# A change to a kernel

A Trainium2 kernel in raw Bass. Each change is traced through the code before it is run; then its result is given, and at the end why.

## The inputs

From the reference program:

~~~python
kernel_name = 'mk_prb_d2_jaxref_r8_3534d8'
~~~

The reference program's inputs, by name, type and shape:

~~~text
L0_attn_inputs: float32 [8, 1024, 128]
L0_attn_key_param_tokens: float32 [512, 128]
L0_attn_value_param_tokens: float32 [512, 128]
L0_ffn_norm_scale: float32 [128]
L0_ffn_wg: float32 [128, 16]
L0_ffn_bg: float32 [16]
L0_ffn_w1: float32 [16, 128, 256]
L0_ffn_b1: float32 [16, 256]
L0_ffn_w2: float32 [16, 128, 128]
L0_ffn_b2: float32 [16, 128]
L1_attn_Wq: float32 [128, 128]
L1_attn_Wk: float32 [128, 128]
L1_attn_Wv: float32 [128, 128]
L1_attn_Wb: float32 [128, 4]
L1_attn_conv_q_w: float32 [128, 1, 4]
L1_attn_conv_k_w: float32 [128, 1, 4]
L1_attn_conv_v_w: float32 [128, 1, 4]
L1_attn_rms_w: float32 [32]
L1_attn_Wo: float32 [128, 128]
L1_ffn_w_gate: float32 [352, 128]
L1_ffn_w_up: float32 [352, 128]
L1_ffn_w_down: float32 [128, 352]
~~~

## The kernel

This version passes the check below. Parts that the changes do not touch are left out, as marked.

~~~python
import math
from contextlib import ExitStack
import numpy as np
import concourse.bass as bass
from concourse import mybir
F32 = mybir.dt.float32
F32R = mybir.dt.float32r
BF16 = mybir.dt.bfloat16
I32 = mybir.dt.int32
ALU = mybir.AluOpType
ACT = mybir.ActivationFunctionType
AX = mybir.AxisListType.X
P = 128
BATCH, SEQ, DIM = 8, 1024, 128
TOKENS = BATCH * SEQ
TILE = 512
SUBS = TILE // P
TILES = TOKENS // TILE
# ... lines 19 to 25 left out
HEADS, HD = 4, 32
TAPS = 4
CH = 32
# ... lines 29 to 32 left out
GROUPS = SEQ // GROUP
# ... lines 34 to 40 left out
        self.eng, self.sem, self.base, self.n = eng, sem, base, 0
# ... lines 42 to 45 left out
def wait_free(eng, sem, t, per_tile, depth=2):
    if isinstance(t, int) and t < depth:
        return
    eng.wait_ge(sem, (t - (depth - 1)) * per_tile)
def wait_landed(eng, sems, t, u, per_tile):
    eng.wait_ge(sems[u], (t // 2 + 1) * per_tile)
# ... lines 52 to 58 left out
def sweep(eng, tiles, stages, straight_steps=0):
    most = max(lag for lag, _ in stages)
    first = max(most + 2 + (most % 2), straight_steps)
    def straight(s):
        for lag, stage in stages:
            if 0 <= s - lag < tiles:
                stage(s - lag, (s - lag) % 2)
    for s in range(first):
        straight(s)
    with eng.Fori(first // 2, tiles // 2) as i:
        for u in range(2):
            for lag, stage in stages:
                stage(2 * i + (u - lag), (u - lag) % 2)
    for s in range(tiles, tiles + most):
        straight(s)
# ... lines 74 to 106 left out
def tile_of(ap, t, u):
    half = slice(GROUPS // 2 * u, GROUPS // 2 * u + GROUPS // 2)
    return ap[half, :, bass.ds(t // 2 * GROUP, GROUP)].rearrange("g p t -> p g t")
def by_group(ap):
    return ap.rearrange("p (g t) -> p g t", t=GROUP)
def broadcast_rows(ap, rows):
    return ap.rearrange("(a n) -> a n", a=1).to_broadcast([rows, ap.shape[0]])
def two_blocks_kernel(nc, x, key, value, norm_scale, wg, bg, w1, b1, w2, b2,
                      Wq, Wk, Wv, Wb, conv_q, conv_k, conv_v, rms_w, Wo, w_gate, w_up, w_down, out):
    with ExitStack() as ctx:
# ... lines 117 to 120 left out
        w = dict(
            setup_sems=[],
            late=ctx.enter_context(nc.semaphore("late_loads")),
# ... lines 124 to 147 left out
        kept = dict(
            kq=scratch("kq_scratch", [GROUPS, P, 2, BATCH * GROUP]),
# ... lines 150 to 157 left out
        def first(name, shape, dt=F32):
# ... lines 159 to 170 left out
        with ExitStack() as front:
# ... lines 172 to 175 left out
            with ExitStack() as raw:
                def until_experts(name, shape, dt=F32):
                    return raw.enter_context(nc.sbuf_tensor(name, shape, dt))
# ... lines 179 to 197 left out
def setup_pass(nc, w, x, key, norm_scale, wg, bg, b1, rms_w, Wo, w_gate, w_up, w_down):
    with ExitStack() as ctx:
        def sb(name, shape, dt=F32):
            return ctx.enter_context(nc.sbuf_tensor(name, shape, dt))
        def sem(name):
            w["setup_sems"].append(ctx.enter_context(nc.semaphore(name)))
            return w["setup_sems"][-1]
# ... lines 205 to 209 left out
        ps = [ctx.enter_context(nc.psum_tensor(f"setup_ps{i}", [P, 512], F32)) for i in range(3)]
        loaded = sem("setup_loaded")
        gpsimd_done, filled = sem("setup_gpsimd"), sem("setup_filled")
        chain_sem, turned, taken = sem("setup_chain"), sem("setup_turned"), sem("setup_taken")
# ... lines 214 to 222 left out
        def _(block):
# ... lines 224 to 248 left out
            def _(pool):
# ... lines 250 to 256 left out
                for h in range(HEADS):
                    rows = slice(HD * h, HD * h + HD)
# ... lines 259 to 351 left out
def turn_pass(nc, w, f, x, value, w1, w2, b2, Wq, Wk, Wv, Wb, conv_q, conv_k, conv_v):
    with ExitStack() as ctx:
        def sb(name, shape, dt=F32):
            return ctx.enter_context(nc.sbuf_tensor(name, shape, dt))
        def sem(name):
            w["setup_sems"].append(ctx.enter_context(nc.semaphore(name)))
            return w["setup_sems"][-1]
# ... lines 359 to 363 left out
        inv = [sb(f"inv{i}", [P, SUBS]) for i in range(2)]
# ... lines 365 to 378 left out
        ps_o = ctx.enter_context(nc.psum_tensor("first_o", [P, SUBS, DIM], F32))
# ... lines 380 to 389 left out
        def _(block):
# ... lines 391 to 406 left out
            def _(dve):
# ... lines 408 to 470 left out
                def add(t, u):
# ... lines 472 to 593 left out
def tokens_pass(nc, w, f):
    with ExitStack() as ctx:
        def sb(name, shape, dt=F32):
            return ctx.enter_context(nc.sbuf_tensor(name, shape, dt))
        def sem(name):
            return ctx.enter_context(nc.semaphore(name))
# ... lines 600 to 605 left out
        ps_o = [ctx.enter_context(nc.psum_tensor(f"tok_o{i}", [P, SUBS, DIM], F32)) for i in range(2)]
# ... lines 607 to 611 left out
        at = 2 * FFN
# ... lines 613 to 623 left out
        GATES_FROM = 4
        ROUNDS = max(MIXED_HERE + 2, GATES_FROM + TILES // 2)
        def gate_tiles(s):
            first = 2 * (s - GATES_FROM)
            return (first, first + 1) if 0 <= first < TILES else ()
        @nc_block(nc)
        def _(block):
            @block.vector
            def _(dve):
# ... lines 633 to 672 left out
                def add(n):
# ... lines 674 to 783 left out
def experts_pass(nc, w, f):
    with ExitStack() as ctx:
        def sb(name, shape, dt=F32):
            return ctx.enter_context(nc.sbuf_tensor(name, shape, dt))
        def sem(name):
            return ctx.enter_context(nc.semaphore(name))
# ... lines 790 to 850 left out
        def _(block):
# ... lines 852 to 879 left out
            def _(pe):
# ... lines 881 to 897 left out
                def down_proj(t, parity, e):
                    bank = ps_y[parity].rearrange("p j d -> p (j d)")
                    if single(e):
# ... lines 901 to 903 left out
                        pe.matmul(bank, w["w2"][:, e, :], glu_a[e % 4][:, :], start=(e == 0), stop=False,
                                  skip_group_check=True).then_inc(down, 1)
# ... lines 906 to 913 left out
                    pe.matmul(bank, w2_lo[:, i, :], hi, start=False, stop=(e == E - 1),
                              skip_group_check=True).then_inc(down_split, 1)
# ... lines 916 to 1001 left out
            def _(dve):
# ... lines 1003 to 1020 left out
                def add(t, parity):
# ... lines 1022 to 1041 left out
                def count(t):
                    dve.wait_ge(added, t + 1)
                    for j in range(SUBS):
                        at = bass.ds(SUBS * t + j, 1)
# ... lines 1046 to 1083 left out
def project_pass(nc, w, kept):
    with ExitStack() as ctx:
        def sb(name, shape, dt=F32):
            return ctx.enter_context(nc.sbuf_tensor(name, shape, dt))
        def sem(name):
            return ctx.enter_context(nc.semaphore(name))
        HIST = TAPS - 1
        NT = TILE // CH
# ... lines 1092 to 1101 left out
        silu_k, silu_v = [sb(f"silu_k{i}", [P, TILE]) for i in range(2)], [sb(f"silu_v{i}", [P, TILE]) for i in range(2)]
        tanh_b, beta = [sb(f"tanh_b{i}", [P, TILE]) for i in range(2)], [sb(f"beta{i}", [P, TILE]) for i in range(2)]
        q_rows = sb("q_rows", [P, TILE])
        k_rows = [sb(f"k_rows{i}", [P, TILE]) for i in range(2)]
        sq = [sb(f"sq{k}", [P, TILE]) for k in range(2)]
# ... lines 1107 to 1113 stand in the diff
        stats_chain, stats_ready = sem("stats3_chain"), sem("stats3_ready")
        stats_rooted, stats_shifted = sem("stats3_rooted"), sem("stats3_shifted")
# ... lines 1116 to 1120 left out
        squared, to_square, inverted = sem("squared"), sem("to_square"), sem("n_inverted")
        out_ready, stored = sem("prj_out_ready"), [sem(f"prj_stored{i}") for i in range(2)]
# ... lines 1123 to 1128 left out
        def _(block):
            @block.gpsimd
            def _(pool):
# ... lines 1132 to 1135 left out
                def heads_invert(t, u):
                    pool.wait_ge(head_chain, 4 * t + 1)
                    pool.tensor_tensor(inv[:, :], n2[:, :], w["minus_half"][:, 0:1].to_broadcast([P, NT]), ALU.pow)\
                        .then_inc(inverted, 1)
# ... lines 1140 to 1142 left out
            def _(dve):
# ... lines 1144 to 1146 left out
                def quant_max(t, u):
# ... lines 1148 to 1152 left out
                def quant_scale(t, u):
# ... lines 1154 to 1172 left out
                def quant_subtract(t, u):
                    dve.wait_ge(round_chain, 2 * t + 1)
                    x = xq[u][:, :, :].rearrange(flat)
                    dve.scalar_tensor_tensor(x, q_over[:, :], FP4_SHIFT * FP4_ONE, x, ALU.add, ALU.subtract)\
# ... lines 1177 to 1182 left out
                def heads_turn(t, u):
                    wait_sent(dve, stored, t, u, 64)
                    dve.wait_ge(squashed, 4 * t + 4)
                    if not (isinstance(t, int) and t == 0):
                        dve.wait_ge(out_ready, 2 * t)
# ... lines 1188 to 1195 stand in the diff
                    dve.wait_ge(squared, 2 * t + 1)
                    wait_free(dve, inverted, t, 1, depth=1)
                    dve.tensor_reduce(n2[:, :], sums(0), AX, ALU.add).then_inc(head_chain, 1)
                def sum_q(t, u):
                    dve.wait_ge(squared, 2 * t + 2)
                    dve.tensor_reduce(w["q_norm2"][:, bass.ds(t, 1), :].rearrange("p a n -> p (a n)"), sums(1),
                                      AX, ALU.add).then_inc(head_chain, 1)
                def divide_k(t, u):
                    dve.wait_ge(inverted, t + 1)
                    r = k_rows[u][:, :].rearrange("p (n d) -> p n d", d=HD)
                    dve.tensor_tensor(r, r, inv[:, :].unsqueeze(2).to_broadcast([P, NT, HD]), ALU.mult)\
                       .then_inc(head_chain, 1)
                def back_k(t, u):
# ... lines 1209 to 1211 left out
                    dve.tensor_tensor(kb_out[u][:, :], k_out[u][:, :], beta[u][:, :], ALU.mult)\
                       .then_inc(out_ready, 1)
                def lower_n(t, u):
                    dve.wait_ge(nT_ready, t + 1)
# ... lines 1216 to 1222 stand in the diff
            def _(act):
                for part in (nT_hi[0], nT_lo[0]):
                    act.activation(part[:, 0:HIST], w["ident"][:, 0:HIST], ACT.Copy, scale=0.0).then_inc(no_past, 1)
                def normalise(t, u):
                    if isinstance(t, int) and t == 2:
# ... lines 1228 to 1230 left out
                    for j in range(SUBS):
                        at = bass.ds(SUBS * t + j, 1)
                        act.activation(xn[u][:, j, :], acc[:, at, :].rearrange("p a d -> p (a d)"), ACT.Identity,
                                       scale=w["rs2"][:, at], bias=w["shift"][:, at]).then_inc(xn_ready, 1)
                def square(t, u):
                    for k, rows in enumerate((k_rows[u], q_rows)):
                        act.wait_ge(to_square, 2 * t + k + 1)
                        act.activation(sq[k][:, :], rows[:, :], ACT.Square).then_inc(squared, 1)
# ... lines 1239 to 1247 left out
                def keep_n(t, u):
                    act.wait_ge(n_turned, t + 1)
                    wait_free(act, convolved, t, 4)
                    act.activation(nT_hi[u][:, HIST:], ps_n[:, :], ACT.Copy).then_inc(nT_ready, 1)
# ... lines 1252 to 1282 left out
            def _(pe):
# ... lines 1284 to 1314 left out
                def betas(t, u):
                    if not (isinstance(t, int) and t == 0):
# ... lines 1317 to 1320 left out
                sweep(pe, TILES, [(1, lambda t, u: convolve(t, u, (0,))), (0, turn), (1, turn_q),
                                  (1, lambda t, u: convolve(t, u, (1, 2))), (1, betas)])
            @block.sync
            def _(sp):
                def store_q(t, u):
                    sp.wait_ge(qT_ready, t + 1)
# ... lines 1327 to 1333 stand in the diff
                      .then_inc(stored[u], 16)
                def store_query(t, u):
                    sp.wait_ge(squashed, 4 * t + 1)
                    sp.dma_start(tile_of(kept["kq"][:, :, 1, :], t, u), by_group(q_out[u][:, :]))\
                      .then_inc(query_stored[u], 16)
                sweep(sp, TILES, [(1, store_query), (1, store_q), (2, store)])
                for u in range(2):
                    sp.wait_ge(q_stored[u], 16 * TILES // 2)
                    sp.wait_ge(stored[u], 64 * TILES // 2)
                    sp.wait_ge(query_stored[u], 16 * TILES // 2)
def delta_pass(nc, w, kept):
    with ExitStack() as ctx:
        def sb(name, shape, dt=F32):
            return ctx.enter_context(nc.sbuf_tensor(name, shape, dt))
        def sem(name):
            return ctx.enter_context(nc.semaphore(name))
        def ps(name, shape):
            return ctx.enter_context(nc.psum_tensor(name, shape, F32))
        CG = GROUP // CH
        HB = BATCH // 2
        k_in = [sb(f"k_in{i}", [P, NCH, CH]) for i in range(2)]
# ... lines 1355 to 1392 stand in the diff
        def _(block):
            @block.sync
            def _(sp):
                whole = "p n t -> p (n t)"
                def load_k(g):
                    if g >= 2:
                        sp.wait_ge(grammed, QUARTERS * (g - 1))
# ... lines 1400 to 1426 stand in the diff
            def _(pool):
                fill = Chain(pool, eye_filled, 0)
# ... lines 1429 to 1443 stand in the diff
                            wait_before_product(pe, passed, gram_taken, n - 1)
                        for i in range(8):
                            for rows in heads():
# ... lines 1447 to 1506 stand in the diff
                    for quarter in quarters:
                        act.wait_ge(grammed, QUARTERS * g + quarter + 1)
                        act.activation(lt[:, :, 8 * quarter:8 * quarter + 8].rearrange("p c n -> p n c"),
                                       ps_g[quarter % 2][:, :, 0, :], ACT.Copy).then_inc(lt_copied, 1)
# ... lines 1511 to 1542 stand in the diff
            def _(dve):
                def take_gram(g, quarter):
                    if quarter == 0 and g >= 4:
                        dve.wait_ge(out_done, STEPS * (g - 3))
                    part = slice(8 * quarter, 8 * quarter + 8)
                    dve.wait_ge(lt_copied, QUARTERS * g + quarter + 1)
                    dve.tensor_tensor(ak[g % 4][:, 0, part, :], ps_g[quarter % 2][:, :, 1, :],
                                      w["upper"][:, 1, :].unsqueeze(1).to_broadcast([P, 8, CH]), ALU.mult)\
# ... lines 1551 to 1557 stand in the diff
                def multiply(g, j):
# ... lines 1559 to 1571 stand in the diff
                        multiply(g, j)
                    for g, j in columns:
                        subtract(g, j)
                def turn_t(g):
# ... lines 1576 to 1629 stand in the diff
                    take_gram(0, quarter)
                turn_gram(0)
# ... lines 1632 to 1642 stand in the diff
def finish_pass(nc, w, kept, out):
    with ExitStack() as ctx:
        def sb(name, shape, dt=F32):
            return ctx.enter_context(nc.sbuf_tensor(name, shape, dt))
        def sem(name):
            return ctx.enter_context(nc.semaphore(name))
        def ps(name, shape):
            return ctx.enter_context(nc.psum_tensor(name, shape, F32))
        NT = TILE // CH
        NB = FFN // FP4
        o_in = [sb(f"o_in{i}", [P, TILE]) for i in range(2)]
        x_in = [sb(f"x_in{i}", [P, TILE]) for i in range(2)]
        rows, sq = sb("o_rows", [P, TILE]), sb("o_sq", [P, TILE])
        m2, inv = sb("o_m2", [P, NT]), sb("o_inv", [P, NT])
# ... lines 1657 to 1665 left out
        ps_u = [[ps(f"fin_{a}{i}", [P, 512]) for i in range(2)] for a in "gu"]
        ps_h = [ps(f"fin_h{c}", [P, TILE]) for c in range(3)]
# ... lines 1668 to 1674 stand in the diff
        h_chain, h_ready, h_turned, h_copied = sem("h_chain"), sem("h_ready"), sem("h_turned"), sem("h_copied")
        down, final, stored = sem("ffn_down"), sem("final"), [sem(f"fin_stored{i}") for i in range(2)]
# ... lines 1677 to 1683 left out
        def _(block):
            @block.gpsimd
# ... lines 1686 to 1699 stand in the diff
                def store(t, u):
                    sp.wait_ge(final, t + 1)
                    sp.dma_start(out.rearrange("b s d -> (b s) d").rearrange("(j p) d -> p j d", p=P)
                                 [:, bass.ds(SUBS * t, SUBS), :], result[u][:, :, :]).then_inc(stored[u], 16)
                sweep(sp, TILES, [(0, load), (2, store)])
                for u in range(2):
                    sp.wait_ge(stored[u], 16 * TILES // 2)
            @block.tensor
            def _(pe):
                def up_proj(t, u, subtiles):
                    wait_landed(pe, x_loaded, t, u, 16)
                    for j in subtiles:
                        for a, read, done in ((0, silued, gate_up), (1, up_copied, up)):
                            if not (isinstance(t, int) and t == 0 and j < 2):
# ... lines 1714 to 1725 left out
                def project(t, u):
                    pe.wait_ge(o_ready, t + 1)
# ... lines 1728 to 1730 left out
                    for j in range(SUBS):
# ... lines 1732 to 1735 left out
                        for c, (at, n) in enumerate(FCH):
# ... lines 1737 to 1739 left out
                sweep(pe, TILES, [(2, turn_h), (0, lambda t, u: up_proj(t, u, (0, 1))), (2, project),
                                  (0, lambda t, u: up_proj(t, u, (2, 3)))])
            @block.scalar
            def _(act):
                def silu(t, u, subtiles):
                    wait_free(act, joined, t, 1)
                    for j in subtiles:
                        act.wait_ge(gate_up, SUBS * t + j + 1)
                        act.activation(gated[u][:, j, :], ps_u[0][j % 2][:, 0:FFN], ACT.Silu).then_inc(silued, 1)
# ... lines 1749 to 1756 stand in the diff
                        if c == 0 and not (isinstance(t, int) and t == 0):
                            act.wait_ge(down, t)
                        act.activation(hT[c][0:n, :], ps_h[c][0:n, :], ACT.Copy).then_inc(h_copied, 1)
                def size_h(t, u):
                    for h in range(2):
                        act.wait_ge(h_scaled, 2 * t + h + 1)
                        if not (isinstance(t, int) and t == 0):
# ... lines 1764 to 1768 left out
                def finish(t, u):
                    act.wait_ge(down, t + 1)
                    wait_sent(act, stored, t, u, 16)
                    act.activation(result[u][:, :, :], ps_f[:, :, :], ACT.Copy).then_inc(final, 1)
                act.wait_ge(c_set, 1)
                sweep(act, TILES, [(1, square_o), (2, copy_h), (0, lambda t, u: silu(t, u, (0, 1))),
# ... lines 1775 to 1801 stand in the diff
                    wait_free(dve, h_turned, t, 3)
                    dve.wait_ge(silued, SUBS * (t + 1))
# ... lines 1804 to 1807 left out
                spread = lambda a, h: a.rearrange("p (j g) -> p j g", j=SUBS)[:, 2 * h:2 * h + 2, :].unsqueeze(3)\
                                       .to_broadcast([P, 2, NB, FP4])
                def max_h(t, u):
                    dve.wait_ge(joined, t + 1)
                    if not (isinstance(t, int) and t == 0):
# ... lines 1813 to 1815 left out
                def scale_h(t, u):
# ... lines 1817 to 1838 left out
                def subtract_h(h):
                    def stage(t, u):
                        dve.wait_ge(round_chain, 4 * t + 1 + h)
                        x = half(hid[u], h)
                        dve.scalar_tensor_tensor(x, half(over, h), FP4_SHIFT * FP4_ONE, x, ALU.add, ALU.subtract)\
                           .then_inc(round_chain, 1)
                    return stage
                def multiply_h(h):
                    def stage(t, u):
                        dve.wait_ge(round_chain, 4 * t + 3 + h)
                        dve.wait_ge(h_chain, 4 * t + 4)
# ... lines 1850 to 1856 stand in the diff
_INS = ["L0_attn_inputs", "L0_attn_key_param_tokens", "L0_attn_value_param_tokens", "L0_ffn_norm_scale", "L0_ffn_wg",
        "L0_ffn_bg", "L0_ffn_w1", "L0_ffn_b1", "L0_ffn_w2", "L0_ffn_b2", "L1_attn_Wq", "L1_attn_Wk", "L1_attn_Wv",
# ... lines 1859 to 1873 left out
~~~

## The check

Each version is built for the chip and then run in the instruction-level simulator with its race detector on. The run must end, and the outputs must be finite and agree with the reference within bounds. A version can fail by a data race, a semaphore race, a deadlock, NaN or inf, wrong values, a read of memory that it has not written, or a refusal by the build. The simulator fills memory that was never written with NaN and refuses most reads of bytes that still belong to an earlier tile.

## Change 1, to the kernel above

~~~diff
--- before.py
+++ after.py
@@ -1107,7 +1107,8 @@
         n2, inv = sb("n2", [P, NT]), sb("inv_n", [P, NT])
         k_out = [sb(f"k_out{i}", [P, TILE]) for i in range(2)]
         kb_out, q_out = [sb(f"kb_out{i}", [P, TILE]) for i in range(2)], [sb(f"q_out{i}", [P, TILE]) for i in range(2)]
-        v_out = [sb(f"v_out{i}", [P, TILE]) for i in range(2)]
+        v_cols, v_rows = sb("v_cols", [P, TILE]), [sb(f"v_rows{i}", [P, TILE]) for i in range(2)]
+        v_weighed = sem("v_weighed")
         ps_n = ctx.enter_context(nc.psum_tensor("prj_n", [P, TILE], F32))
         ps_q = ctx.enter_context(nc.psum_tensor("prj_q", [P, TILE], F32))
         ps_k = [ctx.enter_context(nc.psum_tensor(f"prj_{i}", [P, TILE], F32)) for i in range(4)]
@@ -1188,8 +1189,11 @@
                     dve.transpose(k_rows[u][:, :], silu_k[u][:, :]).then_inc(to_square, 1)
                     dve.transpose(q_rows[:, :], q_out[u][:, :]).then_inc(to_square, 1)
                     dve.wait_ge(beta_ready, t + 1)
-                    dve.tensor_tensor(v_out[u][:, :], silu_v[u][:, :], beta[u][:, :], ALU.mult)\
-                       .then_inc(out_ready, 1)
+                    dve.tensor_tensor(v_cols[:, :], silu_v[u][:, :], beta[u][:, :], ALU.mult)\
+                       .then_inc(v_weighed, 1)
+                def turn_v(t, u):
+                    dve.wait_ge(v_weighed, t + 1)
+                    dve.transpose(v_rows[u][:, :], v_cols[:, :]).then_inc(out_ready, 1)
                 def sums(k):
                     return sq[k][:, :].rearrange("p (n d) -> p n d", d=HD)
                 def sum_k(t, u):
@@ -1216,7 +1220,7 @@
                     wait_free(dve, convolved, t, 4)
                     dve.tensor_tensor(nT_lo[u][:, HIST:], ps_n[:, :], nT_hi[u][:, HIST:], ALU.subtract)\
                        .then_inc(nT_lo_ready, 1)
-                sweep(dve, TILES, [(2, heads_turn), (0, quant_max), (2, sum_k), (0, quant_scale), (2, sum_q),
+                sweep(dve, TILES, [(2, heads_turn), (0, quant_max), (2, turn_v), (2, sum_k), (0, quant_scale), (2, sum_q),
                                    (0, quant_invert), (0, quant_divide), (0, lower_n), (0, quant_add),
                                    (0, quant_subtract), (0, quant_multiply), (2, divide_k), (2, back_k)])
             @block.scalar
@@ -1327,7 +1331,7 @@
                     sp.dma_start(kept["xq"][:, bass.ds(TILE * t, TILE)], qT[u][:, :]).then_inc(q_stored[u], 16)
                 def store(t, u):
                     sp.wait_ge(out_ready, 2 * t + 2)
-                    sp.dma_start(tile_of(kept["v"], t, u), by_group(v_out[u][:, :])).then_inc(stored[u], 16)
+                    sp.dma_start(tile_of(kept["v"], t, u), by_group(v_rows[u][:, :])).then_inc(stored[u], 16)
                     sp.dma_start(tile_of(kept["k"], t, u), by_group(k_out[u][:, :])).then_inc(stored[u], 16)
                     sp.dma_start(tile_of(kept["kr"], t, u), by_group(k_rows[u][:, :])).then_inc(stored[u], 16)
                     sp.dma_start(tile_of(kept["kq"][:, :, 0, :], t, u), by_group(kb_out[u][:, :]))\
@@ -1355,38 +1359,35 @@
         kq_in = [sb(f"kq_in{i}", [P, 2, NCH, CH]) for i in range(4)]
         v_in = [sb(f"v_in{i}", [P, NCH, CH]) for i in range(2)]
         lt = sb("lt", [P, CH, NCH])
-        lower = [sb(f"lower{i}", [P, CH, CH]) for i in range(2)]
-        tinv = [sb(f"tinv{i}", [P, CH, CH]) for i in range(2)]
+        lower = [sb(f"lower{i}", [P, CH, CH]) for i in range(3)]
+        tinv = [sb(f"tinv{i}", [P, CH, CH]) for i in range(3)]
         prod = [sb(f"solve_prod{i}", [P, CH, CH]) for i in range(2)]
         tt = [sb(f"tt{i}", [P, NCH, CH]) for i in range(2)]
         ak = [sb(f"ak{i}", [P, 2, NCH, CH]) for i in range(4)]
         o_buf = [sb(f"o_buf{i}", [P, NCH, CH]) for i in range(2)]
-        S = [sb(f"S{h}", [P, HB, HD]) for h in range(2)]
         ST = [sb(f"ST{h}", [P, HB, HD]) for h in range(2)]
-        rT = [sb(f"rT{h}", [P, HB, CH]) for h in range(2)]
-        r = [sb(f"r{h}", [P, HB, CH]) for h in range(2)]
+        r = [sb(f"r{h}", [P, HB, HD]) for h in range(2)]
         mid = [sb(f"mid{h}", [P, HB, HD]) for h in range(2)]
         ps_g = [ps(f"dl_g{i}", [P, 8, 2, CH]) for i in range(2)]
-        ps_s = [ps(f"dl_s{h}", [P, HB, 128]) for h in range(2)]
-        ps_m = [ps(f"dl_m{h}", [P, HB, CH]) for h in range(2)]
-        idle_in, ps_idle, idle_set = sb("idle_in", [P, 512], BF16), ps("dl_idle", [P, 512]), sem("idle_set")
+        ps_rm = [ps(f"dl_rm{h}", [P, 2, 2 * HB, HD]) for h in range(2)]
+        ps_r = [ps_rm[h][:, 0, 0:HB, :] for h in range(2)]
+        ps_m = [ps_rm[h][:, 1, 0:HB, :] for h in range(2)]
+        ps_o = [ps(f"dl_o{h}", [P, 4 * HB, HD]) for h in range(2)]
+        ps_st = ps("dl_st", [P, 4, HB, HD])
         k_loaded, v_loaded = [sem(f"dl_k_loaded{i}") for i in range(2)], [sem(f"dl_v_loaded{i}") for i in range(2)]
+        kr_loaded = [sem(f"dl_kr_loaded{i}") for i in range(2)]
         grammed, gram_taken, lt_copied = sem("grammed"), sem("gram_taken"), sem("lt_copied")
         l_turned, eyed, solve = sem("l_turned"), sem("eyed"), [sem(f"solve{i}") for i in range(2)]
         t_ready, zeroed, passed = sem("t_ready"), sem("dl_zeroed"), sem("dl_passed")
-        read_s, rt_ready, r_ready = sem("read_s"), sem("rt_ready"), sem("r_ready")
-        mid_done, mid_ready, out_done = sem("mid_done"), sem("mid_ready"), sem("out_done")
-        s_added, st_ready, o_copied, o_stored = sem("s_added"), sem("st_ready"), sem("o_copied"), [sem(f"o_stored{i}") for i in range(2)]
+        read_k, read_q, r_ready = sem("read_k"), sem("read_q"), sem("r_ready")
+        mid_done, mid_ready, st_done, out_done = sem("mid_done"), sem("mid_ready"), sem("st_done"), sem("out_done")
+        st_ready, o_copied, o_stored = sem("st_ready"), sem("o_copied"), [sem(f"o_stored{i}") for i in range(2)]
         eye, eye_filled = sb("eye", [P, CH, CH]), sem("eye_filled")
         STEPS = 2 * CG
         QUARTERS = 4
-        HALF = 11
+        HALF = 15
         SOLVE = 2 * (CH - 1)
-        ALONE_AT = {1: 3, 2: 1, 5: 3, 6: 1, 7: 1}
-        TAKE_AT = {1: 0, 3: 1, 5: 2, 7: 3}
-        PAIRS_AT = {9: 4, 10: 1, 11: 1, 13: 4, 14: 1}
-        LAST_AT = {k: (3, 1, 1)[k % 4 - 1] for k in range(16) if k % 4}
-        GRAM_PLACES = {0: (0,), 1: (1,), 2: (2,), 3: (3,)}
+        GRAM_AT = {1: (0,), 2: (1, 2), 3: (3,)}
         def heads():
             return [slice(HD * h, HD * h + HD) for h in range(HEADS)]
         @nc_block(nc)
@@ -1400,27 +1401,28 @@
                     sp.dma_start(k_in[g % 2][:, :, :].rearrange(whole), kept["k"][g, :, :])\
                       .then_inc(k_loaded[g % 2], 16)
                     if g >= 4:
-                        sp.wait_ge(read_s, STEPS * (g - 3))
+                        sp.wait_ge(read_q, STEPS * (g - 3))
                     sp.dma_start(kq_in[g % 4][:, :, :, :].rearrange("p a n t -> p a (n t)"), kept["kq"][g, :, :, :])\
                       .then_inc(k_loaded[g % 2], 16)
                     if g >= 4:
                         sp.wait_ge(out_done, STEPS * (g - 3))
                     sp.dma_start(ak[g % 4][:, 1, :, :].rearrange(whole), kept["kr"][g, :, :])\
-                      .then_inc(k_loaded[g % 2], 16)
+                      .then_inc(kr_loaded[g % 2], 16)
                 def load_v(g):
                     if g >= 2:
-                        sp.wait_ge(rt_ready, STEPS * (g - 1))
+                        sp.wait_ge(r_ready, STEPS * (g - 1))
                     sp.dma_start(v_in[g % 2][:, :, :].rearrange(whole), kept["v"][g, :, :])\
                       .then_inc(v_loaded[g % 2], 16)
                 load_k(0)
                 load_k(1)
                 load_v(0)
                 load_k(2)
+                load_k(3)
                 for g in range(GROUPS):
                     if g + 1 < GROUPS:
                         load_v(g + 1)
-                    if g + 3 < GROUPS:
-                        load_k(g + 3)
+                    if g + 4 < GROUPS:
+                        load_k(g + 4)
                 for u in range(2):
                     sp.wait_ge(o_stored[u], 16 * GROUPS // 2)
             @block.gpsimd
@@ -1429,15 +1431,13 @@
                 fill.step(pool.memset(eye[:, :, :], 0.0))
                 fill.step(pool.affine_select(out=eye[:, :, :], in_=eye[:, :, :], compare_op=ALU.not_equal, fill=1.0,
                                              base=0, pattern=[[1, CH], [-1, CH]], channel_multiplier=0))
-                pool.memset(idle_in[:, :], 0.0).then_inc(idle_set, 1)
                 for h in range(2):
-                    pool.memset(S[h][:, :, :], 0.0).then_inc(zeroed, 1)
                     pool.memset(ST[h][:, :, :], 0.0).then_inc(zeroed, 1)
             @block.tensor
             def _(pe):
                 def gram(g, quarters):
                     if quarters[0] == 0:
-                        pe.wait_ge(k_loaded[g % 2], 48 * (g // 2 + 1))
+                        pe.wait_ge(k_loaded[g % 2], 32 * (g // 2 + 1))
                     for quarter in quarters:
                         n = QUARTERS * g + quarter
                         if n >= 2:
@@ -1447,60 +1447,56 @@
                                 mm = pe.matmul(ps_g[quarter % 2][rows, i, :, :], k_in[g % 2][rows, 8 * quarter + i, :],
                                                kq_in[g % 4][rows, :, 8 * quarter + i, :], start=True, stop=True)
                         mm.then_inc(grammed, 1)
-                def stay_awake(times):
-                    for _ in range(times):
-                        pe.matmul(ps_idle[:, :], idle_in[:, 0:P], idle_in[:, :], start=True, stop=True)
+                def products(h, c, out, stationary, moving, start):
+                    for b in range(HB):
+                        n = (HB * h + b) * CG + c
+                        for rows in heads():
+                            mm = pe.matmul(out[rows, b, :], stationary[rows, n, :], moving[rows, b, :],
+                                           start=start and b == 0, stop=b == HB - 1, skip_group_check=True)
+                    return mm
                 def scan(g):
-                    def while_waiting(place):
-                        stay_awake(3 if place % 2 else 2)
-                        if g + 2 < GROUPS and place in GRAM_PLACES:
-                            gram(g + 2, GRAM_PLACES[place])
+                    kq, rows_k, inverse = kq_in[g % 4], ak[g % 4], tt[g % 2]
                     for c in range(CG):
                         at = [g * STEPS + 2 * c + h for h in range(2)]
+                        first = g == 0 and c == 0
                         for h in range(2):
-                            if g == 0 and c == 0:
-                                pe.wait_ge(zeroed, 4)
+                            if first:
+                                pe.wait_ge(zeroed, 2)
                             else:
                                 pe.wait_ge(st_ready, at[h] - 1)
+                            products(h, c, ps_r[h], kq[:, 0, :, :], ST[h], True)\
+                                .then_inc(read_k, 1)
+                        for h in range(2):
+                            if not first:
                                 wait_before_product(pe, passed, o_copied, at[h] - 1)
-                            for b in range(HB):
-                                n = (HB * h + b) * CG + c
-                                for rows in heads():
-                                    mm = pe.matmul(ps_s[h][rows, b, 0:64], ST[h][rows, b, :], kq_in[g % 4][rows, :, n, :],
-                                                   start=(b == 0), stop=False, skip_group_check=True)
-                            mm.then_inc(read_s, 1)
-                        while_waiting(2 * c)
+                            products(h, c, ps_o[h], kq[:, 1, :, :], ST[h], True)\
+                                .then_inc(read_q, 1)
+                        if g + 3 < GROUPS and c in GRAM_AT:
+                            gram(g + 3, GRAM_AT[c])
                         if c == 0:
                             pe.wait_ge(t_ready, g + 1)
+                            pe.wait_ge(kr_loaded[g % 2], 16 * (g // 2 + 1))
                         for h in range(2):
                             wait_before_product(pe, passed, r_ready, at[h] + 1)
-                            for b in range(HB):
-                                n = (HB * h + b) * CG + c
-                                for rows in heads():
-                                    mm = pe.matmul(ps_m[h][rows, b, :], tt[g % 2][rows, n, :], r[h][rows, b, :],
-                                                   start=True, stop=True)
-                            mm.then_inc(mid_done, 1)
-                        stay_awake(2)
+                            products(h, c, ps_m[h], inverse, r[h], True)\
+                                .then_inc(mid_done, 1)
                         for h in range(2):
                             wait_before_product(pe, passed, mid_ready, at[h] + 1)
-                            for b in range(HB):
-                                n = (HB * h + b) * CG + c
-                                for rows in heads():
-                                    mm = pe.matmul(ps_s[h][rows, b, 32:96], mid[h][rows, b, :], ak[g % 4][rows, :, n, :],
-                                                   start=False, stop=(b == HB - 1), skip_group_check=True)
-                            mm.then_inc(out_done, 1)
-                        while_waiting(2 * c + 1)
-                pe.wait_ge(idle_set, 1)
-                gram(0, range(QUARTERS))
-                gram(1, range(QUARTERS))
+                            products(h, c, ps_st[:, h, :, :], rows_k[:, 1, :, :], mid[h],
+                                     first and h == 0).then_inc(st_done, 1)
+                        for h in range(2):
+                            products(h, c, ps_o[h], rows_k[:, 0, :, :], mid[h], False)\
+                                .then_inc(out_done, 1)
+                for g in range(3):
+                    gram(g, range(QUARTERS))
                 for g in range(GROUPS):
                     scan(g)
             @block.scalar
             def _(act):
                 def set_eye(g):
-                    if g >= 2:
-                        act.wait_ge(t_ready, g - 1)
-                    act.activation(tinv[g % 2][:, :, :], eye[:, :, :], ACT.Copy).then_inc(eyed, 1)
+                    if g >= 3:
+                        act.wait_ge(t_ready, g - 2)
+                    act.activation(tinv[g % 3][:, :, :], eye[:, :, :], ACT.Copy).then_inc(eyed, 1)
                 def copy_gram(g, quarters):
                     if quarters[0] == 0 and g >= 1:
                         act.wait_ge(l_turned, g)
@@ -1511,32 +1507,36 @@
                 def scan(g):
                     if g >= 2:
                         act.wait_ge(o_stored[g % 2], 16 * (g // 2))
-                    if g + 2 < GROUPS:
-                        set_eye(g + 2)
+                    if g + 3 < GROUPS:
+                        set_eye(g + 3)
                     for c in range(CG):
                         at = [g * STEPS + 2 * c + h for h in range(2)]
-                        if g + 2 < GROUPS and 2 * c in GRAM_PLACES:
-                            copy_gram(g + 2, GRAM_PLACES[2 * c])
+                        if g + 3 < GROUPS and c in GRAM_AT:
+                            copy_gram(g + 3, GRAM_AT[c])
                         for h in range(2):
                             act.wait_ge(mid_done, at[h] + 1)
                             if not (g == 0 and c == 0):
                                 act.wait_ge(out_done, at[h] - 1)
-                            act.activation(mid[h][:, :, :], ps_m[h][:, :, :], ACT.Copy).then_inc(mid_ready, 1)
+                            act.activation(mid[h][:, :, :], ps_m[h], ACT.Copy).then_inc(mid_ready, 1)
                         for h in range(2):
-                            act.wait_ge(s_added, at[h] + 1)
+                            act.wait_ge(st_done, at[h] + 1)
+                            act.wait_ge(read_q, at[h] + 1)
+                            act.activation(ST[h][:, :, :], ps_st[:, h, :, :], ACT.Copy).then_inc(st_ready, 1)
+                        for h in range(2):
+                            act.wait_ge(out_done, at[h] + 1)
                             chunks = o_buf[g % 2][:, :, :].rearrange("p (b c) t -> p b c t", c=CG)
-                            act.activation(chunks[:, HB * h:HB * h + HB, c, :], ps_s[h][:, :, 32:64], ACT.Copy)\
+                            act.activation(chunks[:, HB * h:HB * h + HB, c, :], ps_o[h][:, 0:HB, :], ACT.Copy)\
                                .then_inc(o_copied, 1)
-                        if g + 2 < GROUPS and 2 * c + 1 in GRAM_PLACES:
-                            copy_gram(g + 2, GRAM_PLACES[2 * c + 1])
                     act.wait_ge(o_copied, STEPS * (g + 1))
                     act.dma_start(kept["o"][g, :, :], o_buf[g % 2][:, :, :].rearrange("p n t -> p (n t)"))\
                        .then_inc(o_stored[g % 2], 16)
                 act.wait_ge(eye_filled, 2)
                 set_eye(0)
+                copy_gram(0, range(QUARTERS))
                 set_eye(1)
-                copy_gram(0, range(QUARTERS))
+                set_eye(2)
                 copy_gram(1, range(QUARTERS))
+                copy_gram(2, range(QUARTERS))
                 for g in range(GROUPS):
                     scan(g)
             @block.vector
@@ -1551,7 +1551,7 @@
                        .then_inc(gram_taken, 1)
                 def turn_gram(g):
                     dve.wait_ge(lt_copied, QUARTERS * (g + 1))
-                    dve.transpose(lower[g % 2][:, :, :].rearrange("p c i -> p (c i)"),
+                    dve.transpose(lower[g % 3][:, :, :].rearrange("p c i -> p (c i)"),
                                   lt[:, :, :].rearrange("p c n -> p (c n)")).then_inc(l_turned, 1)
                     dve.wait_ge(l_turned, g + 1)
                     dve.wait_ge(eyed, g + 1)
@@ -1559,13 +1559,13 @@
                     m, n = j + 1, CH - 1 - j
                     if j > 0:
                         dve.wait_ge(solve[g % 2], SOLVE * (g // 2) + 2 * j)
-                    dve.tensor_tensor(prod[g % 2][:, m:, 0:m], lower[g % 2][:, m:, j:m].to_broadcast([P, n, m]),
-                                      tinv[g % 2][:, j:m, 0:m].to_broadcast([P, n, m]), ALU.mult)\
+                    dve.tensor_tensor(prod[g % 2][:, m:, 0:m], lower[g % 3][:, m:, j:m].to_broadcast([P, n, m]),
+                                      tinv[g % 3][:, j:m, 0:m].to_broadcast([P, n, m]), ALU.mult)\
                        .then_inc(solve[g % 2], 1)
                 def subtract(g, j):
                     m = j + 1
                     dve.wait_ge(solve[g % 2], SOLVE * (g // 2) + 2 * j + 1)
-                    dve.tensor_tensor(tinv[g % 2][:, m:, 0:m], tinv[g % 2][:, m:, 0:m], prod[g % 2][:, m:, 0:m],
+                    dve.tensor_tensor(tinv[g % 3][:, m:, 0:m], tinv[g % 3][:, m:, 0:m], prod[g % 2][:, m:, 0:m],
                                       ALU.subtract).then_inc(solve[g % 2], 1)
                 def eliminate(*columns):
                     for g, j in columns:
@@ -1576,54 +1576,35 @@
                     dve.wait_ge(solve[g % 2], SOLVE * (g // 2 + 1))
                     if g >= 2:
                         dve.wait_ge(mid_done, STEPS * (g - 1))
-                    dve.transpose(tt[g % 2][:, :, :].rearrange("p n i -> p i n"), tinv[g % 2][:, :, :])\
+                    dve.transpose(tt[g % 2][:, :, :].rearrange("p n i -> p i n"), tinv[g % 3][:, :, :])\
                        .then_inc(t_ready, 1)
                 def residue(g, c, h):
                     at = g * STEPS + 2 * c + h
-                    dve.wait_ge(read_s, at + 1)
+                    dve.wait_ge(read_k, at + 1)
                     if c == 0 and h == 0:
                         dve.wait_ge(v_loaded[g % 2], 16 * (g // 2 + 1))
                     if not (g == 0 and c == 0):
-                        dve.wait_ge(r_ready, at - 1)
                         dve.wait_ge(mid_done, at - 1)
                     v = v_in[g % 2][:, :, :].rearrange("p (b c) t -> p b c t", c=CG)[:, HB * h:HB * h + HB, c, :]
-                    dve.tensor_tensor(rT[h][:, :, :], v, ps_s[h][:, :, 0:32], ALU.subtract).then_inc(rt_ready, 1)
-                    dve.wait_ge(rt_ready, at + 1)
-                    dve.transpose(r[h][:, :, :].rearrange("p b v -> p (b v)"),
-                                  rT[h][:, :, :].rearrange("p b c -> p (b c)")).then_inc(r_ready, 1)
-                def update(g, c, h):
-                    at = g * STEPS + 2 * c + h
-                    dve.wait_ge(out_done, at + 1)
-                    if g == 0 and c == 0:
-                        dve.wait_ge(zeroed, 4)
-                    else:
-                        dve.wait_ge(st_ready, at - 1)
-                    dve.tensor_tensor(S[h][:, :, :], S[h][:, :, :], ps_s[h][:, :, 64:96], ALU.add)\
-                       .then_inc(s_added, 1)
-                    dve.wait_ge(s_added, at + 1)
-                    dve.transpose(ST[h][:, :, :].rearrange("p b v -> p (b v)"),
-                                  S[h][:, :, :].rearrange("p b d -> p (b d)")).then_inc(st_ready, 1)
+                    dve.tensor_tensor(r[h][:, :, :], v, ps_r[h], ALU.subtract).then_inc(r_ready, 1)
                 def scan(g):
-                    late, soon = g + 1, g + 2
-                    alone = iter(range(HALF, CH - 1))
-                    beside = iter(range(HALF))
-                    for k in range(4 * CG):
-                        if k % 4 < 2:
-                            residue(g, k // 4, k % 2)
-                        else:
-                            update(g, k // 4, k % 2)
-                        if soon < GROUPS:
-                            for _ in range(ALONE_AT.get(k, 0)):
-                                eliminate((late, next(alone)))
-                            if k in TAKE_AT:
-                                take_gram(soon, TAKE_AT[k])
-                                if TAKE_AT[k] == QUARTERS - 1:
-                                    turn_gram(soon)
-                            for _ in range(PAIRS_AT.get(k, 0)):
-                                eliminate((late, next(alone)), (soon, next(beside)))
-                        elif late < GROUPS:
-                            for _ in range(LAST_AT.get(k, 0)):
-                                eliminate((late, next(alone)))
+                    late, soon, next_gram = g + 1, g + 2, g + 3
+                    second = iter(range(HALF, CH - 1))
+                    first = iter(range(HALF))
+                    for c in range(CG):
+                        for h in range(2):
+                            residue(g, c, h)
+                        if late < GROUPS:
+                            for i in range(4):
+                                if soon < GROUPS and 4 * c + i < HALF:
+                                    eliminate((late, next(second)), (soon, next(first)))
+                                else:
+                                    eliminate((late, next(second)))
+                        if next_gram < GROUPS and c in GRAM_AT:
+                            for quarter in GRAM_AT[c]:
+                                take_gram(next_gram, quarter)
+                    if next_gram < GROUPS:
+                        turn_gram(next_gram)
                     if late < GROUPS:
                         turn_t(late)
                 for quarter in range(QUARTERS):
@@ -1632,11 +1613,16 @@
                 for j in range(QUARTERS):
                     eliminate((0, j))
                     take_gram(1, j)
+                eliminate((0, QUARTERS))
                 turn_gram(1)
+                start = QUARTERS + 1
                 for j in range(HALF):
-                    eliminate((0, QUARTERS + j), (1, j))
-                for j in range(QUARTERS + HALF, CH - 1):
+                    eliminate((0, start + j), (1, j))
+                for j in range(start + HALF, CH - 1):
                     eliminate((0, j))
+                    if j - start - HALF < QUARTERS:
+                        take_gram(2, j - start - HALF)
+                turn_gram(2)
                 turn_t(0)
                 for g in range(GROUPS):
                     scan(g)
@@ -1668,7 +1654,7 @@
         ps_f = ps("fin_f", [P, SUBS, DIM])
         o_loaded = [sem(f"o_loaded{i}") for i in range(2)]
         x_loaded = [sem(f"x_in_loaded{i}") for i in range(2)]
-        turned, squared, inverted = sem("o_turned"), sem("o_squared"), sem("o_inverted")
+        divided, squared, inverted = sem("o_divided"), sem("o_squared"), sem("o_inverted")
         o_chain, o_ready, up, silued, joined = sem("o_chain"), sem("o_ready"), sem("ffn_up"), sem("silued"), sem("joined")
         gate_up, up_copied = sem("ffn_gate_up"), sem("up_copied")
         h_scaled, h_sized, h_over, c_set = sem("h_scaled"), sem("h_sized"), sem("h_over_ready"), sem("c_set")
@@ -1686,14 +1672,14 @@
             def _(pool):
                 pool.memset(minus_c[:, :], -FP4_SHIFT * FP4_ONE).then_inc(c_set, 1)
                 def invert_o(t, u):
-                    pool.wait_ge(o_chain, 3 * t + 2)
+                    pool.wait_ge(o_chain, 2 * t + 2)
                     pool.tensor_tensor(inv[:, :], m2[:, :], w["minus_half"][:, 0:1].to_broadcast([P, NT]), ALU.pow).then_inc(inverted, 1)
                 sweep(pool, TILES, [(1, invert_o)])
             @block.sync
             def _(sp):
                 def load(t, u):
                     cols = bass.ds(TILE * t, TILE)
-                    wait_free(sp, turned, t, 1)
+                    wait_free(sp, divided, t, 1)
                     sp.dma_start(by_group(o_in[u][:, :]), tile_of(kept["o"], t, u)).then_inc(o_loaded[u], 16)
                     wait_free(sp, up, t, SUBS)
                     sp.dma_start(x_in[u][:, :], kept["xq"][:, cols]).then_inc(x_loaded[u], 16)
@@ -1749,8 +1735,10 @@
                         act.wait_ge(up, SUBS * t + j + 1)
                         act.activation(lifted[u][:, j, :], ps_u[1][j % 2][:, 0:FFN], ACT.Copy).then_inc(up_copied, 1)
                 def square_o(t, u):
-                    act.wait_ge(turned, t + 1)
-                    act.activation(sq[:, :], rows[:, :], ACT.Square).then_inc(squared, 1)
+                    wait_landed(act, o_loaded, t, u, 16)
+                    if not (isinstance(t, int) and t == 0):
+                        act.wait_ge(o_chain, 2 * t - 1)
+                    act.activation(sq[:, :], o_in[u][:, :], ACT.Square).then_inc(squared, 1)
                 def copy_h(t, u):
                     for c, (at, n) in enumerate(FCH):
                         act.wait_ge(h_turned, 3 * t + c + 1)
@@ -1775,27 +1763,24 @@
                                    (1, size_h), (2, finish), (0, lambda t, u: silu(t, u, (2, 3)))])
             @block.vector
             def _(dve):
-                def turn_o(t, u):
-                    wait_landed(dve, o_loaded, t, u, 16)
-                    if not (isinstance(t, int) and t == 0):
-                        dve.wait_ge(o_ready, t)
-                    dve.transpose(rows[:, :], o_in[u][:, :]).then_inc(turned, 1)
                 def sum_o(t, u):
-                    dve.wait_ge(turned, t + 1)
                     dve.wait_ge(squared, t + 1)
+                    wait_free(dve, inverted, t, 1, depth=1)
                     dve.tensor_reduce(m2[:, :], sq[:, :].rearrange("p (n d) -> p n d", d=HD), AX, ALU.add)\
                        .then_inc(o_chain, 1)
                 def mean_o(t, u):
-                    dve.wait_ge(o_chain, 3 * t + 1)
+                    dve.wait_ge(o_chain, 2 * t + 1)
                     dve.scalar_tensor_tensor(m2[:, :], w["q_norm2"][:, bass.ds(t, 1), :].rearrange("p a n -> p (a n)"),
                                              EPS * HD * HD, m2[:, :], ALU.mult, ALU.add).then_inc(o_chain, 1)
                 def divide_o(t, u):
                     dve.wait_ge(inverted, t + 1)
-                    r = rows[:, :].rearrange("p (n d) -> p n d", d=HD)
-                    dve.tensor_tensor(r, r, inv[:, :].unsqueeze(2).to_broadcast([P, NT, HD]), ALU.mult)\
-                       .then_inc(o_chain, 1)
+                    if not (isinstance(t, int) and t == 0):
+                        dve.wait_ge(o_ready, t)
+                    by_head = "p (n d) -> p n d"
+                    dve.tensor_tensor(rows[:, :].rearrange(by_head, d=HD), o_in[u][:, :].rearrange(by_head, d=HD),
+                                      inv[:, :].unsqueeze(2).to_broadcast([P, NT, HD]), ALU.mult).then_inc(divided, 1)
                 def back_o(t, u):
-                    dve.wait_ge(o_chain, 3 * t + 3)
+                    dve.wait_ge(divided, t + 1)
                     wait_free(dve, down, t, 1)
                     dve.transpose(oN[u][:, :], rows[:, :]).then_inc(o_ready, 1)
                 def join(t, u):
@@ -1850,7 +1835,7 @@
                         x = half(hid[u], h).rearrange(groups, k=FP4)
                         dve.tensor_tensor(x, x, spread(h_scale[:, :], h), ALU.mult).then_inc(h_ready, 1)
                     return stage
-                sweep(dve, TILES, [(1, turn_o), (1, join), (1, sum_o), (1, max_h), (1, mean_o), (1, scale_h),
+                sweep(dve, TILES, [(1, join), (1, sum_o), (1, max_h), (1, mean_o), (1, scale_h),
                                    (1, invert_h), (1, divide_h(0)), (1, divide_h(1)), (1, negate_h),
                                    (1, divide_o), (1, back_o), (1, add_h(0)), (1, add_h(1)),
                                    (1, subtract_h(0)), (1, subtract_h(1)), (1, multiply_h(0)), (1, multiply_h(1))])
~~~

### Trace

1. Hunks in order.
- project buffers: `v_out` becomes `v_cols` (single) and `v_rows[2]`, plus semaphore `v_weighed`.
- `heads_turn` writes `v_cols`; new `turn_v` transposes into `v_rows[u]` and increments `out_ready`. The DVE sweep gains `(2, turn_v)`, and `store` sends `v_rows[u]`.
- delta buffers: `lower` and `tinv` go to three slots; `S`, `rT` and the idle tensors go; `ps_rm[h]`, `ps_o[h]` and `ps_st` replace `ps_s` and `ps_m`. `kr_loaded[2]` is new, with `read_k`, `read_q`, `st_done`, and the constant `GRAM_AT`; `HALF` goes from 11 to 15.
- SP: the `kr` DMA moves from `k_loaded` to `kr_loaded`, and the prefetch is one group deeper.
- Pool: two `ST` memsets, `zeroed` 2.
- PE: `products`, new `scan`, gram wait 32 in place of 48.
- ACT: eye slots mod 3; `ST` is copied from `ps_st`.
- DVE: `residue` without transpose, `update` removed, new elimination schedule.
- finish: `turn_o` removed, `o_chain` at 2 per tile, `divided` replaces `turned`.

2. Project pass. Is `v_cols`, a single buffer, overwritten too early? `heads_turn(t)` first does `dve.wait_ge(out_ready, 2 * t)`. Each tile increments `out_ready` by two, once in `turn_v` and once in `back_k`, so the transpose of tile t-1 has completed. `turn_v` waits `v_weighed >= t + 1`, which covers the same-engine read after write. `v_rows[u]` reuse is covered by `wait_sent(dve, stored, t, u, 64)` in the earlier `heads_turn`. Readers of `silu_v` release through `out_ready`, which now comes later in the chain, so it still implies the multiply.

3. Algebra and layout. `v` is stored [time, value]. `ps_r = kb.T @ ST` gives [time, value], so `v - ps_r` needs no turn. `ps_m = tt.T @ r` is as before. `ps_st` = kr[time, d].T @ mid[time, value] = [d, value], which is the `ST` layout. `ps_o` = q.T @ ST + ak.T @ mid = [time, value]. The finish pass then takes `o_in` directly as rows, and only `back_o` turns it. Values agree.

4. PSUM size. Each of `ps_g` x2, `ps_rm` x2, `ps_o` x2 and `ps_st` is 512 fp32, one bank: seven banks. That fits.

5. Start flags. `start=start and b == 0` clears the bank in each quadrant once, and b = 1..3 overwrite on clear bits. In `ps_rm[h]`, the start for `ps_m` clears bits of `ps_r`, which is not accumulating. In `ps_st` only `first and h == 0` starts; h = 1 finds clear bits and overwrites, then both halves accumulate. In `ps_o` the q products start and the mid products add. Numerically sound.

6. Elimination with CG = 4, GROUPS = 8. Before the scans: (0,0..3), (0,4), (0,5..19) beside (1,0..14), then (0,20..30). In a scan, `second` yields 15..30, sixteen items, with 4 x 4 calls; `first` yields 0..14, fifteen items under `4 * c + i < HALF`. `set_eye(g+3)` waits `t_ready >= g+1`, which is `turn_t(g)` at the end of DVE scan g-1. `lower[g % 3]` is rewritten only by `turn_gram(g+3)`, after group g is solved. Counts close.

7. Could gram prefetch deadlock? In scan(0) c=1, PE `gram(3,(0,))` needs `k_loaded[1] >= 64`. `load_k(3)` waits `grammed >= 8`, met before the scans. Quarter 2 at c=2 waits `gram_taken` for quarter 0, taken at the end of DVE c=1. In a middle group, load_k(5)'s kq waits `read_q >= STEPS*2` and PE needs it in scan(2) at c=1, after that count is met. No cycle.

8. `kr_loaded`. SP issues load_k(0), load_k(1), load_v(0), load_k(2), load_k(3) before any scan. The kr DMA has a guard only for `g >= 4` (`sp.wait_ge(out_done, ...)`). Is kr(0) known to have landed before kr(2) is issued? load_k(2) waits only `grammed >= 4`. That follows `pe.wait_ge(k_loaded[0], 32)`, and kr(0) no longer increments `k_loaded`. Previously the 48 included it. So kr(0) and kr(2) can both be in flight on `kr_loaded[0]`, 16 each.

9. PE in scan(0), c=0 does `pe.wait_ge(kr_loaded[g % 2], 16 * (g // 2 + 1))`, that is `>= 16`. Both DMAs increment that semaphore. Does the common SP queue order them? The Trainium skill's page "DMA: Bandwidth & Descriptors" says completion is not FIFO per issuing engine, and that two DMAs in flight sharing one semaphore let a wait pass before the first has landed. Nothing between them waits on kr(0). Likewise kr(1) and kr(3) can both be in flight on `kr_loaded[1]`.

10. Does a later trip repair it? kr(4) waits `out_done >= 8`, the end of scan(0). PE waits `kr_loaded[0] >= 32` only in scan(2), so kr(4) may be issued and incrementing before that wait. The data buffer `ak` is four deep, the semaphore set only two, and the mismatch persists. Whether the wait can be met by different increments is not settled here.

11. By contrast `v_loaded`: load_v(g+2) waits `r_ready >= STEPS*(g+1)`, which follows the `v_loaded` wait of group g. `k_loaded`: load_k(g+2) waits `grammed` of group g, which follows its wait. Both close.

12. Bank sharing in `ps_st`. PE issues h=0 products, increments `st_done`, then issues h=1 into `ps_st[:, 1]`, needing only `mid_ready >= at[1] + 1`. ACT produced that before reaching its `ST[0]` copy, which waits `st_done >= at[0] + 1`. So ACT reads `ps_st[:, 0]` while PE may write `ps_st[:, 1]`: same bank, same quadrants, no ordering. The skill's "PSUM — Partial Sum Buffer" page calls this a collision even on disjoint columns. This is a fault, met after the `kr_loaded` wait in the same chunk.

13. Other banks. PE writes `ps_m[h]` after `r_ready`, so the DVE read of `ps_r[h]` is over. PE writes the next `ps_r[h]` after `st_ready`, which follows ACT's `mid` copy. `ps_o[h]` is guarded by `o_copied` and `out_done`. `ST[h]` is rewritten after `read_q`, which is after `read_k` in PE order.

14. Finish pass. `sq` is rewritten after `o_chain >= 2t - 1`, the sum of tile t-1. `m2` waits `inverted`. `rows` waits `o_ready >= t`. `o_in[u]` is reloaded after `divided`, which follows `squared` of that tile. `invert_o` waits `2t + 2`, the mean. All close.

15. Weighing. Two suspected faults stand: a perhaps ambiguous wait on `kr_loaded`, present from the first loads and met at c=0 before any `mid` exists, and the `ps_st` bank overlap shortly after. The first is met earlier in program and in time, so the forecast is a semaphore race, with the bank conflict as the main alternative.

Verdict before the run: it fails with a semaphore race (chance of passing: 10 in 100).

### Result

The version failed with a data race.

~~~text
PsumBankConflict: PSUM bank conflict (core 0): Activation READ(dl_st) and the earlier PE WRITE(dl_st) both use PSUM bank 6, partitions 0-31, and nothing orders them: the earlier instruction is PE instruction #4112 and engine Activation is only synchronized with PE instructions through #4099.
Prior Instruction I-8349 :  PE Matmult out=[dt.float32@dl_st_set+224:[[512, 32], [1, 32]]] in=[dt.float32@mid1_set+96:[[128, 32], [1, 32]], dt.float32@ak0_set+1920:[[2048, 32], [1, 32]]] start_tensor_calc=False stop_tensor_calc=True tile_size=(32, 32) tile_position=(0, 0) 
Current Instruction I-14518 : ACT Activation wait:S[read_q]>=1 out=[dt.float32@ST0_set:[[128, 128], [1, 128]]] in=[dt.float32@dl_st_set:[[512, 128], [1, 128]], 0, 1, 0] func=ActivationFunctionType.Copy  update:S[st_ready]++1
~~~

## Trying a fix

Step 12 found this: I-14518 reads `ps_st[:, 0]` while PE #4112, the `mid1` product at dl_st+224, writes bank 6; Activation knows PE only through #4099. Both copies must follow `st_done` of h = 1. The `kr_loaded` of steps 8-10 gets one semaphore per `ak` slot.

~~~diff
--- before.py
+++ after.py
@@ -1376,5 +1376,5 @@
         ps_st = ps("dl_st", [P, 4, HB, HD])
         k_loaded, v_loaded = [sem(f"dl_k_loaded{i}") for i in range(2)], [sem(f"dl_v_loaded{i}") for i in range(2)]
-        kr_loaded = [sem(f"dl_kr_loaded{i}") for i in range(2)]
+        kr_loaded = [sem(f"dl_kr_loaded{i}") for i in range(4)]
         grammed, gram_taken, lt_copied = sem("grammed"), sem("gram_taken"), sem("lt_copied")
         l_turned, eyed, solve = sem("l_turned"), sem("eyed"), [sem(f"solve{i}") for i in range(2)]
@@ -1408,5 +1408,5 @@
                         sp.wait_ge(out_done, STEPS * (g - 3))
                     sp.dma_start(ak[g % 4][:, 1, :, :].rearrange(whole), kept["kr"][g, :, :])\
-                      .then_inc(kr_loaded[g % 2], 16)
+                      .then_inc(kr_loaded[g % 4], 16)
                 def load_v(g):
                     if g >= 2:
@@ -1476,5 +1476,5 @@
                         if c == 0:
                             pe.wait_ge(t_ready, g + 1)
-                            pe.wait_ge(kr_loaded[g % 2], 16 * (g // 2 + 1))
+                            pe.wait_ge(kr_loaded[g % 4], 16 * (g // 4 + 1))
                         for h in range(2):
                             wait_before_product(pe, passed, r_ready, at[h] + 1)
@@ -1520,5 +1520,5 @@
                             act.activation(mid[h][:, :, :], ps_m[h], ACT.Copy).then_inc(mid_ready, 1)
                         for h in range(2):
-                            act.wait_ge(st_done, at[h] + 1)
+                            act.wait_ge(st_done, at[1] + 1)
                             act.wait_ge(read_q, at[h] + 1)
                             act.activation(ST[h][:, :, :], ps_st[:, h, :, :], ACT.Copy).then_inc(st_ready, 1)
~~~

PE issues the h = 1 state products after `mid_ready`, which ACT has already given, so the later wait makes no cycle; PE's next `ps_st` writes follow both `st_ready` counts. Load g + 4 of `kr` waits for `out_done` of scan g, hence after PE's wait on that semaphore. Two more semaphores are needed. A fault in the later elimination, finish pass or left-out lines could still show, but the printed counts close. Chance of passing: 82 in 100.

The patched version passed the check.

The run confirms the whole patch under the check, not on a chip. The new wait cures the bank fault, and the shared bank stays. It gives up the overlap of ACT's half 0 copy with PE's half 1 products. Step 4's seven banks leave an eighth, so a bank per half could keep that overlap, if half 1's first products also ran with `start`. The three `kr_loaded` hunks were not tested alone; the failing run had not reported that semaphore.

## Why change 1 failed

The rule is the Trainium skill's page "PSUM — Partial Sum Buffer": two engines may not touch one bank × quadrant unordered, whichever columns they use. Before the change `ps_s` had one 512-value tensor per `h`, a bank for each half, so a read of half 0 could not meet a write of half 1.

On a chip. Where the two accesses overlap in time, the skill page gives `PSUM_COLLISION`, mostly wrong data for the reader and status 1004 (not run).

The trace in hindsight. Step 12 found the reported pair. Step 15 went wrong in placing `kr_loaded` first because it is "met earlier in program and in time". That took program position for certainty.

The printed code separates the two. kr(2) is issued only after k(1), kq(1), kr(1), v(0) and `grammed` at 4, and PE reaches the `kr_loaded` wait only after its `k_loaded` waits, which include loads that SP issued behind kr(0). For `ps_st`, no wait on any schedule orders half 1's write with the read of half 0.

kr(2)'s increments are ordered neither after PE's wait nor after those of kr(0), which steps 8 to 10 took for a fault without weighing PE's earlier `k_loaded` waits. The failing run names a PE instruction beyond that wait in program order and reports no race on it. That settles nothing about a chip, where no run shows whether the wait can pass early. The patched version removes the bank hazard, since the copies wait for both halves; each `ak` slot also has its own semaphore.

To carry over. When per-half PSUM tensors are merged into one bank, check that waits order each engine's reads and writes of one half with another engine's reads and writes of the other half in the same quadrant. Of two suspected faults, the one that comes first in the program need not be the one that the run reports.
